# A change to a kernel

A Trainium2 kernel in raw Bass. Each change is traced through the code before it is run; then its result is given, and at the end why.

## The inputs

From the reference program:

~~~python
kernel_name = 'mk_gps_d1_gnn_r8_7016b1'
~~~

The reference program's inputs, by name, type and shape:

~~~text
x: float32 [6250, 256]
src: int32 [200000]
dst: int32 [200000]
L0_gnn_mask_embed: float32 [256]
L0_gnn_Wl: float32 [3, 256, 256]
L0_gnn_Wr: float32 [3, 256, 256]
L0_gnn_b: float32 [3, 256]
L0_gnn_gamma: float32 [3, 256]
L0_gnn_beta: float32 [3, 256]
L0_gnn_rmean: float32 [3, 256]
L0_gnn_rvar: float32 [3, 256]
L0_mix_wq: float32 [256, 256]
L0_mix_wk: float32 [256, 256]
L0_mix_wv: float32 [256, 256]
L0_mix_wo: float32 [256, 256]
L0_mix_bo: float32 [256]
L0_mix_ln_k_g: float32 [64]
L0_mix_ln_k_b: float32 [64]
L0_mix_ln_v_g: float32 [64]
L0_mix_ln_v_b: float32 [64]
L0_ffn_gate_w: float32 [256, 16]
L0_ffn_gate_b: float32 [16]
L0_ffn_w1: float32 [16, 256, 512]
L0_ffn_b1: float32 [16, 512]
L0_ffn_w2: float32 [16, 512, 256]
L0_ffn_b2: float32 [16, 256]
L0_ffn_gamma: float32 [256]
L0_ffn_beta: float32 [256]
~~~

## The kernel

This version passes the check below. Parts that the changes do not touch are left out, as marked.

~~~python
from contextlib import ExitStack, contextmanager
import concourse.bass as bass
from concourse import mybir
F32, F32R, BF16 = mybir.dt.float32, mybir.dt.float32r, mybir.dt.bfloat16
I32 = mybir.dt.int32
U32 = mybir.dt.uint32
ALU = mybir.AluOpType
ACT = mybir.ActivationFunctionType
X_AXIS = mybir.AxisListType.X
P = 128
N, D, EDGES, LAYERS = 6250, 256, 200000, 3
HALVES = D // P
# ... lines 13 to 20 left out
GROUP = 8
QUADS = 4
ECHUNKS = -(-EDGES // P)
ITERS = -(-ECHUNKS // (GROUP * QUADS))
# ... lines 25 to 31 stand in the diff
BATCHES = 12
SLOTS = 4
HEADS, HEAD = 4, 64
E, FF = 16, 512
# ... lines 36 to 41 left out
    def sem(name):
        taken.append(nc.alloc_semaphore(name))
        return taken[-1]
# ... lines 45 to 49 left out
        self.eng, self.sem, self.base, self.k, self.at = eng, sem, 0, 0, 0
# ... lines 51 to 59 left out
class Count:
# ... lines 61 to 64 left out
    def value(self, times=1, over=1):
# ... lines 66 to 71 left out
def after(eng, sem, count, times=1, over=1):
    v = count.value(times, over)
# ... lines 74 to 84 left out
class StepCount:
    def __init__(self, eng, sem, per, first):
        self.eng, self.sem, self.per, self.first = eng, sem, per, first
    def begin(self, t):
        self.at, self.k = (t + -self.first).value(times=self.per), 0
# ... lines 90 to 95 left out
    def finish(self):
        if self.k < self.per:
            self.eng.sem_inc(self.sem, self.per - self.k)
def rows(ap):
    return ap[0:FULL * P, :].rearrange("(t p) w -> p t w", p=P)
def index_stage(nc, mem, src, dst):
    with ExitStack() as ctx:
        sb = lambda n, s, d: ctx.enter_context(nc.sbuf_tensor(n, s, d))
        sem = ctx.enter_context(stage_semaphores(nc))
        s_sb, d_sb = sb("src_rows", [P, ETILES, P], I32), sb("dst_rows", [P, ETILES, P], I32)
# ... lines 106 to 111 stand in the diff
        rrows, rcols = rest // P, rest % P
        with nc.Block() as block:
            @block.sync
            def _(sp):
                sp.dma_start(mem.cf[:], mem.cf_dram).then_inc(const_in, 16)
                sp.dma_start(mem.ci[:], mem.ci_dram).then_inc(const_in, 16)
                sp.wait_ge(cleared, 2)
                for t, a in ((s_sb, src), (d_sb, dst)):
                    sp.dma_start(t[:, 0:full, :], a[0:full * P * P].rearrange("(i q p) -> q i p", q=P, p=P)).then_inc(loaded, 16)
                    sp.dma_start(t[0:rrows, full, :], a[full * P * P:full * P * P + rrows * P].rearrange("(q p) -> q p", p=P)).then_inc(loaded, 16)
                    sp.dma_start(t[rrows:rrows + 1, full, 0:rcols], a[EDGES - rcols:EDGES].rearrange("(q p) -> q p", q=1)).then_inc(loaded, 16)
                sp.wait_ge(moved, 1)
                for k in range(4):
                    m = FULL // 4
                    sp.dma_start(mem.xk[:, k * m:(k + 1) * m, :], rows(mem.x)[:, k * m:(k + 1) * m, :]).then_inc(x_in, 16)
                sp.dma_start(mem.xk[0:TAIL, FULL, :], mem.x[FULL * P:N, :]).then_inc(x_in, 16)
# ... lines 128 to 133 stand in the diff
            def _(pool):
                nc.gpsimd.memset(mem.zeros[:], 0.0)
                nc.gpsimd.memset(mem.minus_half[:], -0.5)
                nc.gpsimd.memset(mem.xk[:, FULL, :], 0.0).then_inc(moved, 1)
            @block.vector
            def _(dve):
                step = Steps(dve, own)
                nc.vector.memset(s_sb[:, full, :], 0).then_inc(cleared, 1)
# ... lines 142 to 147 stand in the diff
                step(nc.vector.tensor_scalar(s_sb[:], s_sb[:], P - 1, TILE_BITS + COL_BITS, ALU.bitwise_and, ALU.logical_shift_left))
                step(nc.vector.tensor_tensor(a2[:], a2[:], a3[:], ALU.bitwise_or))
                step(nc.vector.tensor_tensor(a2[:], a2[:], d_sb[:], ALU.bitwise_or))
                step(nc.vector.tensor_tensor(s_sb[:], s_sb[:], a2[:], ALU.bitwise_or))
                step(nc.vector.tensor_tensor(s_sb[:, full, :], s_sb[:, full, :], mem.pad_and, ALU.bitwise_and))
                nc.vector.tensor_tensor(s_sb[:, full, :], s_sb[:, full, :], mem.pad_or, ALU.bitwise_or).then_inc(cells_ready, 1)
                for i in range(ETILES):
                    if i % 4 == 0:
# ... lines 156 to 163 stand in the diff
                    if i % 4 == 3 or i == ETILES - 1:
                        last.then_inc(flipped, 1)
def mix_stage(nc, mem, w):
    with ExitStack() as ctx:
        sb = lambda n, s, d: ctx.enter_context(nc.sbuf_tensor(n, s, d))
        sem = ctx.enter_context(stage_semaphores(nc))
        bank, h, xk, ident = mem.bank, mem.h, mem.xk, mem.ident
# ... lines 171 to 199 left out
        with nc.Block() as block:
            @block.sync
            def _(sp):
# ... lines 203 to 206 left out
                for b in range(P // HEAD):
                    for k, n in enumerate(("ln_v_g", "ln_v_b")):
# ... lines 209 to 212 left out
            def _(pe):
# ... lines 214 to 233 left out
                def add(u):
                    tail = u.n is None and u.c == FULL
                    r, j = TAIL if tail else P, u.slot(2)
                    after(pe, kvn_ready, u + 1)
                    for a in range(HALVES):
                        nc.tensor.matmul(bank[7][:, a * V:a * V + P + 1], kvn[0:r, j, HALVES + a, 0:P], kvn[0:r, j, a, :],
                                         start=False, stop=tail, skip_group_check=True)
                        last = nc.tensor.matmul(bank[7][:, K_COL + a:K_COL + a + 1], kvn[0:r, j, a, 0:P], kvn[0:r, j, a, P:P + 1],
                                                start=False, stop=tail, skip_group_check=True)
                    last.then_inc(kv_added, 1)
                pe.wait_ge(zero_kv, 3)
                def step(t):
                    if (t + 2).exists(TILES):
                        flip(t + 2)
                    if (t + 1).exists(TILES):
                        product(t + 1)
                    if (t + -2).exists(TILES):
                        add(t + -2)
                first_pass(pe, step)
                pe.wait_ge(k_sum_ready, 1)
                for a in range(HALVES):
                    last = nc.tensor.matmul(bank[2][:, a * P:(a + 1) * P], k_sum[:, a, :], ident, start=True, stop=True)
# ... lines 256 to 266 left out
                def flip_again(u):
                    after(pe, xs2, u + 1)
                    after(pe, xt2, u + -1)
                    for a in range(HALVES):
                        last = nc.tensor.transpose(bank[3 + u.slot(2)][:, a * P:(a + 1) * P], xs[:, u.slot(4), a * P:(a + 1) * P], ident)
# ... lines 272 to 280 left out
                def step(t):
                    if (t + 1).exists(TILES):
                        flip_again(t + 1)
                    if t.exists(TILES):
                        mix(t)
                second_pass(pe, step)
            @block.scalar
            def _(act):
                act.wait_ge(w_in, 64)
                act.wait_ge(b_in, 16 * B_LOADS)
                for c in range(CHUNKS):
                    dest = mem.counts[c * CELL_CHUNK:(c + 1) * CELL_CHUNK].rearrange("(p s) -> p s", p=P)
                    act.dma_start(dest[:, 0:TILES * CHUNK].rearrange("p (r m) -> p r m", r=7),
                                  mem.zeros[:].rearrange("p (r m) -> p r m", r=1).to_broadcast([P, 7, 7 * CHUNK])).then_inc(mem.counts_zeroed, 16)
# ... lines 295 to 301 stand in the diff
                def flip_out(u):
                    after(act, xs_flipped, u + 1)
                    after(act, kv_ps, u + -1)
# ... lines 305 to 309 left out
                def step(t):
                    if (t + 2).exists(TILES):
                        flip_out(t + 2)
                        keep(t + 2)
                    if (t + 1).exists(TILES):
                        square(t + 1)
# ... lines 316 to 318 left out
                def again(u):
                    after(act, fl2, u + -3)
                    nc.scalar.copy(xs[:, u.slot(4), :], h[:, u.value(), :]).then_inc(xs2, 1)
# ... lines 322 to 325 left out
                def step(t):
                    if (t + 2).exists(TILES):
                        again(t + 2)
                    if (t + 1).exists(TILES):
                        out(t + 1)
# ... lines 331 to 338 left out
                def step(t):
                    if t.exists(TILES):
                        after(pool, head_var, t + 1)
                        power(nc, mem, hs[:, t.slot(4), :], 2 * HEADS).then_inc(head_rstd, 1)
                first_pass(pool, step)
            @block.vector
            def _(dve):
# ... lines 346 to 362 left out
                def normalise(u):
# ... lines 364 to 366 left out
                    nc.vector.tensor_scalar(xs[:, u.slot(4), :], xk[:, t, :], mean[:, bass.ds(t, 1)], rstd[:, bass.ds(t, 1)], ALU.subtract, ALU.mult).then_inc(xs_ready, 1)
                def scale(u):
# ... lines 369 to 372 left out
                    nc.vector.tensor_tensor(kvn[:, u.slot(2), :, 0:P].rearrange("p b (h d) -> p b h d", d=HEAD),
                                            blocks(kv_bank[u.slot(4)][:, :]), factor, ALU.mult).then_inc(kvn_ready, 1)
                def step(t):
                    own_step.begin(t)
                    if (t + 3).exists(TILES):
                        normalise(t + 3)
                    v = hs[:, t.slot(4), :]
                    if t.exists(TILES):
                        after(dve, sq_ready, t + 1)
                        own_step.issue(nc.vector.tensor_reduce(v, sq[:, t.slot(2), :].rearrange("p (g d) -> p g d", d=HEAD), X_AXIS, ALU.add))
                    if (t + -1).exists(TILES):
                        scale(t + -1)
                    if t.exists(TILES):
                        dve.wait_ge(own_tiles, own_step.at + own_step.k)
                        nc.vector.tensor_scalar(v, v, 1.0 / HEAD, EPS, ALU.mult, ALU.add).then_inc(head_var, 1)
                    own_step.finish()
# ... lines 389 to 404 left out
                for r, a in blocks:
                    last = nc.vector.scalar_tensor_tensor(out=kvb[r, a, r], in0=k_shift[r, :], scalar=v_part[r, a:a + 1], in1=kvb[r, a, r], op0=ALU.mult, op1=ALU.add)
# ... lines 407 to 410 left out
                nc.vector.tensor_scalar(kvb[:], kvb[:], 1.0 / N, None, ALU.mult).then_inc(kvb_ready, 1)
# ... lines 412 to 419 left out
                def step(t):
                    if t.exists(TILES):
                        after(dve, mixed, t + 1)
                        x = xk[:, t.value(), :]
                        nc.vector.tensor_tensor(x, bank[5 + t.slot(2)][:, 0:D], x, ALU.add).then_inc(mix_read, 1)
                second_pass(dve, step)
def ln_rows(nc, dve, step, stats, mean, rstd, tmp, var_ready, rstd_ready, width=D):
# ... lines 427 to 429 left out
    step(nc.vector.tensor_scalar(mean[:], mean[:], 0.5, None, ALU.mult))
    step(nc.vector.tensor_tensor(tmp[:], tmp[:], tmp[:], ALU.mult))
    step(nc.vector.tensor_tensor(rstd[:], v_e, v_o, ALU.add))
    step(nc.vector.tensor_scalar(tmp[:], tmp[:], 0.25, EPS, ALU.mult, ALU.add))
    nc.vector.scalar_tensor_tensor(out=rstd[:], in0=rstd[:], scalar=1.0 / width, in1=tmp[:], op0=ALU.mult, op1=ALU.add).then_inc(var_ready, 1)
# ... lines 435 to 437 left out
def scatter_stage(nc, mem):
    with ExitStack() as ctx:
        sb = lambda n, s, d: ctx.enter_context(nc.sbuf_tensor(n, s, d))
        sem = ctx.enter_context(stage_semaphores(nc))
        bank = mem.bank
        key_rows, key_bits = sb("key_rows", [P, GROUP * P], I32), sb("key_bits", [P, GROUP * P], BF16)
        masked = sb("key_masked", [P, GROUP * P], I32)
        dup_f, dup_in = sb("dup_mask_f", [P, GROUP * P], F32), sem("dup_mask_in")
        dup_mask = sb("dup_mask", [P, GROUP * P], BF16)
        equal = sb("equal", [P, 4, GROUP * P], BF16)
        value = sb("cell_value", [P, QUADS, GROUP], F32)
        earlier, is_dup = sb("earlier", [P, QUADS, GROUP], F32), sb("is_dup", [P, QUADS, GROUP], I32)
        cell = sb("cell_slot", [P, QUADS, GROUP], I32)
        lane, tile_no, bits_a, bits_b = (sb(n, [P, ETILES * P], F32 if n[:1] == "d" else I32) for n in ("dst_lane", "dst_tile", "bits_a", "bits_b"))
        iota = sb("iota_f", [P, P], F32)
        hot_lane, hot_tile = sb("hot_lane", [P, QUADS, GROUP, P], BF16), sb("hot_tile", [P, QUADS, GROUP, TILES], BF16)
        bias15 = sb("bias15", [P, 1], F32)
        keys_in, bits_ready, own, cleared = sem("keys_in"), sem("bits_ready"), sem("scatter_own"), sem("hot_cleared")
# ... lines 456 to 462 stand in the diff
        with nc.Block() as block:
            @block.sync
            def _(sp):
                rows4 = mem.cells_dram[0:ITERS * GQ * P].rearrange("(n q m) -> n q m", q=QUADS, m=GROUP * P)
                sp.dma_start(dup_f[:], mem.dup_mask_dram).then_inc(dup_in, 16)
                sp.dma_start(rows(mem.xm_dram), mem.xk[:, 0:FULL, :]).then_inc(xm_out, 16)
                sp.dma_start(mem.xm_dram[FULL * P:N, :], mem.xk[0:TAIL, FULL, :]).then_inc(xm_out, 16)
                sp.dma_start(mem.h[0:1, 0, :], mem.mask_embed.rearrange("(o d) -> o d", o=1)).then_inc(xm_out, 16)
                slots = mem.slot_rows.rearrange("(p t) d -> p (t d)", p=P)
                whole = XT * D // (7 * CHUNK)
                sp.dma_start(slots[:, 0:whole * 7 * CHUNK].rearrange("p (r m) -> p r m", r=whole),
                             mem.zeros[:].rearrange("p (r m) -> p r m", r=1).to_broadcast([P, whole, 7 * CHUNK])).then_inc(xm_out, 16)
                sp.dma_start(slots[:, whole * 7 * CHUNK:], mem.zeros[:, 0:XT * D - whole * 7 * CHUNK]).then_inc(xm_out, 16)
                with sp.Fori(0, ITERS) as n:
                    sp.wait_ge(masked_done, n + CREDIT)
                    for q in range(QUADS):
                        sp.dma_start(key_rows[32 * q:32 * q + 32, :], rows4[n][q].partition_broadcast(32)).then_inc(keys_in, 16)
# ... lines 480 to 495 stand in the diff
                pe.sem_inc(hots_used, CREDIT)
                pe.wait_ge(cleared, 5)
                nc.tensor.matmul(deg_ps, hot_lane[:, 2, 0, :], hot_tile[:, 2, 0, :], start=True, stop=False, skip_group_check=True)
                def degrees(q):
                    for i in range(GROUP):
                        last = nc.tensor.matmul(deg_ps, hot_lane[:, q, i, :], hot_tile[:, q, i, :], start=False, stop=False, skip_group_check=True)
                    last.then_inc(hots_used, 1)
                with pe.Fori(0, ITERS) as n:
                    pe.wait_ge(bits_ready, n + 1)
                    for q in range(QUADS):
                        for i in range(GROUP):
                            k = GROUP * q + i
# ... lines 508 to 513 left out
                        pe.wait_ge(hots, QUADS * n + q + 1)
                        degrees((q + 2) % QUADS)
                pe.wait_ge(hots, QUADS * ITERS + 1)
                degrees(2)
                pe.wait_ge(hots, QUADS * ITERS + 2)
                degrees(3)
                nc.tensor.matmul(deg_ps, hot_lane[:, 3, 0, :], mem.zero_bf[:, 0:TILES], start=False, stop=True, skip_group_check=True).then_inc(deg_done, 1)
            @block.scalar
            def _(act):
                act.sem_inc(equals, 2)
                act.wait_ge(cleared, 5)
                with act.Fori(0, ITERS) as n:
                    for q in range(QUADS):
                        act.wait_ge(retired, QUADS * n + q + 1)
                        for i in range(GROUP):
                            k = GROUP * q + i
                            act.wait_ge(dots, GQ * n + k + 1 + CREDIT)
                            act.wait_ge(dups, GQ * n + k + 1)
                            nc.scalar.activation(equal[:, k % 4, :], pair(k), ACT.Relu, bias=bias15[:], scale=2.0,
                                                 accum_out=value[:, q, i:i + 1]).then_inc(equals, 1)
            @block.vector
# ... lines 535 to 541 stand in the diff
                nc.vector.memset(hot_tile[:, 2:4], 0.0).then_inc(cleared, 1)
                nc.vector.memset(mem.zero_bf[:], 0.0).then_inc(cleared, 1)
                nc.vector.memset(bias15[:], -15.0).then_inc(cleared, 1)
# ... lines 545 to 554 left out
                with dve.Fori(0, ITERS) as n:
                    step.loop(n, QUADS)
                    dve.wait_ge(keys_in, 64 * n + 64)
                    nc.vector.tensor_tensor(masked[:], key_rows[:], mem.bit_mask.to_broadcast([P, GROUP * P]), ALU.bitwise_and).then_inc(masked_done, 1)
                    dve.wait_ge(masked_done, n + 1 + CREDIT)
                    dve.wait_ge(dots, GQ * n + CREDIT)
                    nc.vector.tensor_scalar(key_bits[:], masked[:], 0.0, 0.5, ALU.not_equal, ALU.subtract).then_inc(bits_ready, 1)
                    for q in range(QUADS):
                        for i in range(GROUP):
                            k = GROUP * q + i
                            dve.wait_ge(equals, GQ * n + k + 3)
                            nc.vector.scalar_tensor_tensor(out=equal[:, k % 4, 0:(i + 1) * P], in0=equal[:, k % 4, 0:(i + 1) * P], scalar=1.0,
                                                           in1=dup_mask[:, (GROUP - 1 - i) * P:], op0=ALU.mult, op1=ALU.mult,
                                                           accum_out=earlier[:, q, i:i + 1]).then_inc(dups, 1)
                        cols = bass.ds(n * GQ + q * GROUP, GROUP)
                        dve.wait_ge(hots_used, QUADS * n + q + CREDIT)
                        flat = lambda t, m: t[:, cols].rearrange("p (g o) -> p g o", o=1).to_broadcast([P, GROUP, m])
                        row = lambda m: iota[:, 0:m].rearrange("p (o j) -> p o j", o=1).to_broadcast([P, GROUP, m])
                        nc.vector.tensor_tensor(hot_lane[:, q], flat(lane, P), row(P), ALU.is_equal)
                        nc.vector.tensor_tensor(hot_tile[:, q], flat(tile_no, TILES), row(TILES), ALU.is_equal).then_inc(hots, 1)
                        dve.wait_ge(dups, GQ * n + GROUP * q + GROUP + 4)
                        dve.wait_ge(retired, QUADS * n + q + 1)
# ... lines 577 to 583 stand in the diff
                step(nc.vector.reduce_max(mem.top[:, 0:1], mem.rdeg[:], X_AXIS))
                nc.vector.reciprocal(mem.rdeg[:], mem.rdeg[:])
def largest_degree(nc, mem):
    with ExitStack() as ctx:
        flipped, topped = (ctx.enter_context(nc.semaphore(n)) for n in ("top_flipped", "topped"))
        with nc.Block() as block:
            @block.tensor
            def _(pe):
                nc.tensor.transpose(mem.bank[0][0:1, 0:P], mem.top[:, 0:1], mem.ident).then_inc(flipped, 1)
            @block.vector
            def _(dve):
                dve.wait_ge(flipped, 1)
                nc.vector.reduce_max(mem.top[0:1, 1:2], mem.bank[0][0:1, 0:P], X_AXIS).then_inc(topped, 1)
                dve.wait_ge(topped, 1)
                nc.vector.tensor_copy(mem.top_int[0:1, 0:1], mem.top[0:1, 1:2])
def gnn_layer(nc, mem, layer, g):
    with ExitStack() as ctx:
        sb = lambda n, s, d: ctx.enter_context(nc.sbuf_tensor(f"{n}_{layer}", s, d))
        new_sem = ctx.enter_context(stage_semaphores(nc))
        sem = lambda n: new_sem(f"{n}_{layer}")
        bank, h, hi, lo = mem.bank, mem.h, mem.h_hi, mem.h_lo
# ... lines 605 to 608 left out
        landed = [sem(f"counts_in{k}") for k in range(SLOTS)]
# ... lines 610 to 612 left out
        with nc.Block() as block:
            @block.sync
            def _(sp):
                def load(n, b):
                    s0, m = batch_tiles(b)
                    k = b % SLOTS
                    if isinstance(n, int) and n == CHUNKS:
                        cells = mem.counts[CHUNKS * CELL_CHUNK:(CHUNKS + 1) * CELL_CHUNK].rearrange("(p s j) -> p s j", p=P, j=CHUNK)[:, s0:s0 + m, 0:P]
                        dest = mem.slot[k][:, 0:m * P].rearrange("p (s j) -> p s j", j=P)
                    else:
                        cells = mem.counts[0:CHUNKS * CELL_CHUNK].rearrange("(n p s) -> n p s", n=CHUNKS, p=P)[n][:, s0 * CHUNK:(s0 + m) * CHUNK]
                        dest = mem.slot[k][:, 0:m * CHUNK]
                    sp.dma_start(dest.bitcast(F32), cells).then_inc(landed[k], 16)
# ... lines 626 to 629 left out
                for i, name in enumerate(("rvar", "gamma", "b", "rmean", "beta")):
# ... lines 631 to 643 left out
            def _(pe):
                pe.sem_inc(z_ps, CREDIT)
# ... lines 646 to 671 left out
                def chunk(n, width, ty):
                    tiles = width // P
                    pe.wait_ge(agg_out, HALVES * n + CREDIT)
                    for b in range(BATCHES):
                        s0, m = batch_tiles(b)
                        pe.wait_ge(split, (s0 + m - 1) // 7 + 1)
                        pe.wait_ge(landed[b % SLOTS], 16 * (BATCHES // SLOTS) * n + 16 * (b // SLOTS + 1))
# ... lines 679 to 728 left out
            def _(dve):
                step = Steps(dve, own)
                dve.sem_inc(z_read, 2)
                dve.sem_inc(agg_out, CREDIT)
# ... lines 733 to 752 left out
                def finish(n, i, t):
# ... lines 754 to 756 left out
                    nc.vector.scalar_tensor_tensor(out=z1, in0=z[:, D:2 * D], scalar=mem.rdeg[:, bass.ds(t, 1)], in1=z1,
                                                   op0=ALU.mult, op1=ALU.add).then_inc(z_read, 1)
# ... lines 759 to 771 left out
def router_stage(nc, mem, f):
    with ExitStack() as ctx:
        sb = lambda n, s, d: ctx.enter_context(nc.sbuf_tensor(n, s, d))
        sem = ctx.enter_context(stage_semaphores(nc))
        bank, h = mem.bank, mem.h
# ... lines 777 to 784 left out
        counts, counts_i, ends = sb("e_counts", [P, E], F32), sb("e_counts_i", [P, E], I32), sb("e_ends", [P, E], F32)
        room, w_e = xm[:].rearrange("p t d -> p (t d)"), E * 2 * TILES
        before, place, keep = (room[:, k * w_e:(k + 1) * w_e].rearrange("p (e m) -> p e m", e=E) for k in range(3))
# ... lines 788 to 795 left out
        with nc.Block() as block:
# ... lines 797 to 809 left out
            def _(pe):
                pe.sem_inc(flipped, CREDIT)
# ... lines 812 to 851 left out
            def _(dve):
                step = Steps(dve, own)
                dve.sem_inc(logit_read, CREDIT)
# ... lines 855 to 862 left out
                def normalise(j, n, t):
                    dve.wait_ge(flipped, 2 * n + CREDIT)
                    nc.vector.tensor_scalar(xs[:, j, :], h[:, t, :], mem.mean[:, bass.ds(t, 1)], mem.rstd[:, bass.ds(t, 1)], ALU.subtract, ALU.mult).then_inc(xs_ready, 1)
# ... lines 866 to 931 left out
def dispatch_stage(nc, mem, f):
    with ExitStack() as ctx:
        sb = lambda n, s, d: ctx.enter_context(nc.sbuf_tensor(n, s, d))
        sem = ctx.enter_context(stage_semaphores(nc))
        xs, where = sb("dispatch_rows", [P, 4, D], F32), sb("dispatch_slot", [P, 4, 2], I32)
        ready, turn = sem("dispatch_ready"), sem("dispatch_turn")
        sent = [sem(f"dispatch_sent{j}") for j in range(4)]
        with nc.Block() as block:
# ... lines 940 to 945 left out
            def _(dve):
                def prepare(u):
# ... lines 948 to 950 left out
                    nc.vector.tensor_copy(where[:, j, :], mem.slots[:, t, :]).then_inc(ready, 1)
                four_steps(dve, 0, FULL, 4, prepare)
            @block.gpsimd
            def _(pool):
                def send(u):
# ... lines 956 to 958 left out
                    pool.sem_inc(turn, 1)
                    for k in range(2):
                        pool.indirect_dma_start(out=mem.slot_rows, out_offset=bass.IndirectOffsetOnAxis(ap=where[0:r, j, k:k + 1], axis=0),
                                                in_=xs[0:r, j, :], in_offset=None).then_inc(sent[j], 16)
# ... lines 963 to 965 left out
def expert_stage(nc, mem):
    with ExitStack() as ctx:
        sb = lambda n, s, d: ctx.enter_context(nc.sbuf_tensor(n, s, d))
        sem = ctx.enter_context(stage_semaphores(nc))
        bank = mem.bank
# ... lines 971 to 985 left out
        with nc.Block() as block:
            @block.sync
            def _(sp):
                for j in range(4):
                    sp.dma_start(xs[:, j, :], load_v[j]).then_inc(x_in[j], 16)
                def step(t):
                    if (t + 6).exists(XT) and (t + 2).exists(XT):
                        after(sp, flipped, t + 3)
                        j = (t + 6).slot(4)
                        sp.dma_start(xs[:, j, :], load_v[(t + 6).value()]).then_inc(x_in[j], 16)
                    if (t + -1).exists(XT):
                        after(sp, y_ready, t)
                        j = (t + -1).slot(2)
                        sp.dma_start(store_v[(t + -1).value()], y[:, j, :]).then_inc(y_out[j], 16)
# ... lines 1000 to 1003 left out
            def _(pe):
                pe.wait_ge(mem.b1_in, 16)
                nc.tensor.transpose(bank[7][:, 0:E * FT], mem.b1_rows[:], mem.ident[0:E * FT, 0:E * FT]).then_inc(b1_flipped, 1)
# ... lines 1007 to 1039 left out
                def step(t):
                    if (t + 2).exists(XT):
                        rows_flip(t + 2)
                    if (t + 1).exists(XT):
                        first_product(t + 1)
                    if t.exists(XT):
                        hidden_flip(t)
                    if (t + -1).exists(XT):
                        second_product(t + -1)
# ... lines 1049 to 1067 left out
                def step(t):
                    if (t + 2).exists(XT):
                        rows_out(t + 2)
                    if t.exists(XT):
                        hidden_out(t)
                    if (t + -1).exists(XT):
                        result_out(t + -1)
# ... lines 1075 to 1091 left out
                def step(t):
                    if (t + 1).exists(XT):
                        hidden_keep(t + 1)
                    if t.exists(XT):
                        hidden_out(t)
                run(dve, step)
def combine_stage(nc, mem, f, out):
    with ExitStack() as ctx:
        sb = lambda n, s, d: ctx.enter_context(nc.sbuf_tensor(n, s, d))
        sem = ctx.enter_context(stage_semaphores(nc))
        bank, h = mem.bank, mem.h
        gamma, beta, b2 = sb("ffn_gamma", [P, D], F32), sb("ffn_beta", [P, D], F32), sb("ffn_b2", [E, D], F32)
        rows_in, where = sb("gathered", [P, 4, 2, D], F32), sb("gather_slot", [P, 4, 2], I32)
# ... lines 1105 to 1116 left out
        with nc.Block() as block:
            @block.sync
            def _(sp):
# ... lines 1120 to 1123 left out
                def step(t):
                    u = t + -1
                    if not u.exists(TILES):
                        return
                    after(sp, res_ready, u + 1)
                    if u.n is None and u.c == FULL:
                        sp.dma_start(out[FULL * P:N, :], res[0:TAIL, u.slot(4), :]).then_inc(stored[u.slot(4)], 16)
                    else:
                        sp.dma_start(out_v[u.value()], res[:, u.slot(4), :]).then_inc(stored[u.slot(4)], 16)
# ... lines 1133 to 1136 left out
            def _(pool):
                def gather(u):
# ... lines 1139 to 1141 left out
                    pool.sem_inc(turn, 1)
                    for k in range(2):
                        pool.indirect_dma_start(out=rows_in[0:r, j, k, :], out_offset=None, in_=mem.slot_out,
                                                in_offset=bass.IndirectOffsetOnAxis(ap=where[0:r, j, k:k + 1], axis=0)).then_inc(gathered[j], 16)
                def step(t):
                    if (t + 3).exists(TILES):
                        gather(t + 3)
                    if t.exists(TILES):
                        after(pool, var_ready, t + 1)
                        power(nc, mem, mv[:, t.slot(2), 1:2], 1).then_inc(rstd_ready, 1)
                run(pool, step)
            @block.tensor
            def _(pe):
                pe.wait_ge(in_b, 48)
                def flip(u):
                    after(pe, weigh_ready, u + 1)
                    after(pe, wT_ready, u + -1)
                    nc.tensor.transpose(bank[u.slot(2)][0:E, 0:P], wrow[:, u.slot(4), :], mem.ident).then_inc(w_flipped, 1)
# ... lines 1160 to 1163 left out
                def step(t):
                    if (t + 2).exists(TILES):
                        flip(t + 2)
                    if (t + 1).exists(TILES):
                        bias(t + 1)
                run(pe, step)
            @block.scalar
            def _(act):
                act.wait_ge(offset_ready, 1)
                def step(t):
                    u = t + 2
                    if not u.exists(TILES):
                        return
                    after(act, res_ready, u + -3)
                    nc.scalar.activation(acc[:, u.slot(4), :], h[:, u.value(), :], ACT.Identity, scale=mem.rstd[:, bass.ds(u.value(), 1)],
                                         bias=offset[:, bass.ds(u.value(), 1)]).then_inc(acc_set, 1)
                    after(act, w_flipped, u + 1)
                    after(act, bias_ps, u + -1)
                    nc.scalar.copy(wT[:, u.slot(2), :], bank[u.slot(2)][0:E, 0:P]).then_inc(wT_ready, 1)
                run(act, step)
            @block.vector
            def _(dve):
                nc.vector.scalar_tensor_tensor(out=offset[:], in0=mem.mean[:], scalar=-1.0, in1=mem.rstd[:], op0=ALU.mult, op1=ALU.mult).then_inc(offset_ready, 1)
                own_step = StepCount(dve, own, 7, FIRST)
                dve.wait_ge(in_b, 48)
                def ask(u):
# ... lines 1190 to 1192 left out
                    nc.vector.tensor_copy(where[:, u.slot(4), :], mem.slots[:, t, :]).then_inc(where_ready, 1)
                def step(t):
                    own_step.begin(t)
                    if (t + 3).exists(TILES):
                        ask(t + 3)
                    u, now, before = t + -1, t.exists(TILES), (t + -1).exists(TILES)
                    a, b, r = acc[:, t.slot(4), :], norm[:, u.slot(4), :], res[:, u.slot(4), :]
                    m, old = mv[:, t.slot(2), :], mv[:, u.slot(2), :]
                    def add(k):
                        return nc.vector.scalar_tensor_tensor(out=a, in0=rows_in[:, t.slot(4), k, :], scalar=mem.gates[:, k, bass.ds(t.value(), 1)],
                                                              in1=a, op0=ALU.mult, op1=ALU.add)
                    if now:
                        after(dve, acc_set, t + 1)
                        after(dve, gathered[t.slot(4)], t + 4, times=32, over=4)
                        own_step.issue(add(0))
                    if before:
                        after(dve, rstd_ready, u + 1)
                        own_step(nc.vector.tensor_scalar(b, acc[:, u.slot(4), :], old[:, 0:1], old[:, 1:2], ALU.subtract, ALU.mult))
                    if now:
                        if not before:
                            own_step.eng.wait_ge(own, own_step.at + own_step.k)
                        own_step.issue(add(1))
                    if before:
                        own_step(nc.vector.tensor_tensor(b, b, gamma[:], ALU.mult))
                    if now:
                        if not before:
                            own_step.eng.wait_ge(own, own_step.at + own_step.k)
                        after(dve, bias_ps, t + 1)
                        nc.vector.tensor_tensor(a, a, bank[2 + t.slot(2)][:, 0:D], ALU.add).then_inc(rows_done, 1)
                    if before:
                        own_step(nc.vector.tensor_tensor(b, b, beta[:], ALU.add))
                    if now:
                        after(dve, rows_done, t + 1)
                        own_step.issue(nc.vector.bn_stats(st[:, t.slot(2), :], a))
                    if before:
                        after(dve, stored[u.slot(4)], u, times=16, over=4)
                        nc.vector.tensor_tensor(r, b, h[:, u.value(), :], ALU.add).then_inc(res_ready, 1)
                    if now:
                        dve.wait_ge(own, own_step.at + own_step.k)
                        dve.sem_inc(aggr_turn, 1)
                        own_step(nc.vector.bn_aggr(m, st[:, t.slot(2), :]))
                        nc.vector.tensor_scalar(m[:, 1:2], m[:, 1:2], EPS, None, ALU.add).then_inc(var_ready, 1)
                    own_step.finish()
# ... lines 1236 to 1238 left out
def program(nc, a, out, stage=9):
    mem = Memory()
    with ExitStack() as ctx:
        sb = lambda n, s, d: ctx.enter_context(nc.sbuf_tensor(n, s, d))
        mem.psum = ctx.enter_context(nc.psum_tensor("psum", [P, 8 * 512], F32))
        mem.bank = [mem.psum[:, k * 512:(k + 1) * 512] for k in range(8)]
        mem.h = sb("h", [P, TILES, D], F32)
        mem.cf = sb("const_f", [P, 3 * P + 1], F32)
        mem.ident, mem.iota, mem.tri = (mem.cf[:, k * P:(k + 1) * P] for k in range(3))
        mem.minus_half = sb("minus_half", [P, 1], F32)
        mem.valid = mem.cf[:, 3 * P:3 * P + 1]
        mem.rdeg, mem.top, mem.top_int = sb("rdeg", [P, TILES], F32), sb("top", [P, 2], F32), sb("top_int", [P, 1], I32)
        mem.x, mem.mask_embed, mem.cf_dram, mem.ci_dram = a["x"], a["L0_gnn_mask_embed"], a["const_f"][:, 0:3 * P + 1], a["const_i"]
# ... lines 1252 to 1257 stand in the diff
        mem.counts_zeroed = ctx.enter_context(nc.semaphore("counts_zeroed"))
# ... lines 1259 to 1267 stand in the diff
            mem.dup_mask_dram = a["const_f"][:, 3 * P + 1:]
            index_stage(nc, mem, a["src"], a["dst"])
# ... lines 1270 to 1278 left out
        with ExitStack() as late:
# ... lines 1280 to 1283 left out
            mem.gates, mem.weigh, mem.slots = sbl("gates", [P, 2, TILES], F32), sbl("weigh", [P, TILES, E], F32), sbl("slots", [P, TILES, 2], I32)
            mem.tile_expert, mem.rank_i = sbl("tile_expert", [1, XT], I32), sbl("rank_i", [P, E], I32)
# ... lines 1286 to 1315 left out
def constants(np):
    p = np.arange(P)
    ident = np.eye(P, dtype=np.float32)
    iota = np.broadcast_to(p.astype(np.float32), (P, P))
    tri = (p[:, None] < p[None, :]).astype(np.float32)
# ... lines 1321 to 1331 stand in the diff
    import numpy as np
    import concourse.bacc as bacc
    from concourse.bass_utils import run_bass_kernel_spmd
    nc = bacc.Bacc("TRN2", target_bir_lowering=False, num_devices=1)
    arrays, a = {}, {}
    for name, value in list({k: inputs[k] for k in INPUTS}.items()) + list(constants(np).items()):
        value = np.ascontiguousarray(value)
        arrays[f"in_{name}"] = value
        a[name] = nc.dram_tensor(f"in_{name}", value.shape, mybir.dt.from_np(value.dtype), kind="ExternalInput").ap()
    out = nc.dram_tensor("out_rows", (N, D), F32, kind="ExternalOutput").ap()
    program(nc, a, out)
    return run_bass_kernel_spmd(nc, [arrays], core_ids=[0]).results[0]["out_rows"]
~~~

## The check

Each version is built for the chip and then run in the instruction-level simulator with its race detector on. The run must end, and the outputs must be finite and agree with the reference within bounds. A version can fail by a data race, a semaphore race, a deadlock, NaN or inf, wrong values, a read of memory that it has not written, or a refusal by the build. The simulator fills memory that was never written with NaN and refuses most reads of bytes that still belong to an earlier tile.

## Change 1, to the kernel above

~~~diff
--- before.py
+++ after.py
@@ -25,7 +25,10 @@
 ECOLS = ITERS * GROUP * QUADS
 ETILES = -(-ECOLS // P)
 DUMMY = (CHUNKS + 1) * CELL_CHUNK
-CELLS = DUMMY + 2 * GROUP * P
+DUMMY_PAD = DUMMY + QUADS * GROUP * P
+CELLS = DUMMY_PAD + GROUP * P
+LANDED = 16 * GROUP
+START = 16
 TAG = 0x20000000
 CREDIT = 1
 EXACT = 4096
@@ -106,6 +109,11 @@
         a2, a3 = sb("cell_tile", [P, ETILES, P], I32), sb("cell_chunk", [P, ETILES, P], I32)
         cleared, loaded, own, cells_ready = sem("edges_cleared"), sem("edges_loaded"), sem("index_own"), sem("cells_ready")
         stored, flipped, const_in = sem("cells_stored"), sem("cells_flipped"), sem("const_in")
+        ends = sb("chunk_ends", [P, 2, ETILES], F32)
+        per_tile = P // GROUP
+        top, low = sb("group_top", [ETILES, per_tile], F32), sb("group_low", [ETILES, per_tile], F32)
+        clash, clash_i = sb("group_clash", [ETILES, per_tile], F32), sb("group_clash_i", [ETILES, per_tile], I32)
+        ends_ready, ends_flipped, clash_ready, clash_out, clash_in = (sem(n) for n in ("ends_ready", "ends_flipped", "clash_ready", "clash_out", "clash_in"))
         x_in, moved, pool_set = sem("x_in"), sem("x_pad_set"), sem("pool_set")
         full = EDGES // (P * P)
         rest = EDGES - full * P * P
@@ -128,6 +136,11 @@
                 sp.wait_ge(cells_ready, 1)
                 store = mem.cells_dram.rearrange("(i q p) -> q i p", q=P, p=P)
                 sp.dma_start(store, s_sb[:]).then_inc(stored, 16)
+                sp.wait_ge(clash_ready, 1)
+                sp.dma_start(mem.waits_dram.rearrange("(i r) -> i r", r=per_tile), clash_i[:]).then_inc(clash_out, 16)
+                sp.wait_ge(clash_out, 16)
+                sp.dma_start(mem.landed_before[:], mem.waits_dram.rearrange("(o m) -> o m", o=1)).then_inc(clash_in, 16)
+                sp.wait_ge(clash_in, 16)
                 sp.wait_ge(stored, 16)
                 sp.wait_ge(x_in, 80)
             @block.gpsimd
@@ -142,6 +155,9 @@
                 nc.vector.memset(d_sb[:, full, :], 0).then_inc(cleared, 1)
                 dve.wait_ge(const_in, 32)
                 dve.wait_ge(loaded, 96)
+                nc.vector.tensor_reduce(ends[:, 0, :], d_sb[:], X_AXIS, ALU.max)
+                step(nc.vector.tensor_reduce(ends[:, 1, :], d_sb[:], X_AXIS, ALU.min))
+                dve.sem_inc(ends_ready, 1)
                 nc.vector.tensor_scalar(a2[:], s_sb[:], PART_BITS, COL_BITS, ALU.logical_shift_right, ALU.logical_shift_left)
                 nc.vector.tensor_scalar(a3[:], d_sb[:], COL_BITS, PART_BITS + TILE_BITS + COL_BITS, ALU.logical_shift_right, ALU.logical_shift_left)
                 nc.vector.tensor_scalar(d_sb[:], d_sb[:], CHUNK - 1, TAG, ALU.bitwise_and, ALU.bitwise_or)
@@ -156,8 +172,19 @@
                         dve.wait_ge(flipped, i // 4 + 1)
                     nc.vector.tensor_scalar(mem.cell_col[:, i * P:(i + 1) * P], mem.bank[i // 4][:, (i % 4) * P:(i % 4 + 1) * P].bitcast(I32),
                                             TAG, None, ALU.bitwise_xor)
+                dve.wait_ge(ends_flipped, 1)
+                chunks = lambda k: mem.bank[5][0:ETILES, k * P:(k + 1) * P].rearrange("i (r g) -> i r g", g=GROUP)
+                nc.vector.memset(clash[:], 1.0)
+                nc.vector.tensor_reduce(top[:], chunks(0), X_AXIS, ALU.max)
+                step(nc.vector.tensor_reduce(low[:], chunks(1)[:, :, 1:], X_AXIS, ALU.min))
+                step(nc.vector.tensor_tensor(clash[:, 1:], top[:, 0:per_tile - 1], low[:, 1:], ALU.is_ge))
+                nc.vector.tensor_scalar(clash_i[:], clash[:], float(LANDED), float(START), ALU.mult, ALU.add).then_inc(clash_ready, 1)
             @block.tensor
             def _(pe):
+                pe.wait_ge(ends_ready, 1)
+                for k in range(2):
+                    last = nc.tensor.transpose(mem.bank[5][0:ETILES, k * P:(k + 1) * P], ends[:, k, :], mem.ident)
+                last.then_inc(ends_flipped, 1)
                 pe.wait_ge(cells_ready, 1)
                 for i in range(ETILES):
                     last = nc.tensor.transpose(mem.bank[i // 4][:, (i % 4) * P:(i % 4 + 1) * P], s_sb[:, i, :].bitcast(F32), mem.ident)
@@ -295,7 +322,7 @@
                 dest = mem.counts[CHUNKS * CELL_CHUNK:(CHUNKS + 1) * CELL_CHUNK].rearrange("(p s j) -> p s j", p=P, j=CHUNK)
                 act.dma_start(dest[:, 0:28, 0:P], mem.zeros[:].rearrange("p (s j) -> p s j", j=P)).then_inc(mem.counts_zeroed, 16)
                 act.dma_start(dest[:, 28:TILES, 0:P], mem.zeros[:, 0:21 * P].rearrange("p (s j) -> p s j", j=P)).then_inc(mem.counts_zeroed, 16)
-                act.dma_start(mem.counts[DUMMY:DUMMY + 2 * GROUP * P].rearrange("(p s) -> p s", p=P), mem.zeros[:, 0:2 * GROUP]).then_inc(mem.counts_zeroed, 16)
+                act.dma_start(mem.counts[DUMMY:CELLS].rearrange("(p s) -> p s", p=P), mem.zeros[:, 0:(CELLS - DUMMY) // P]).then_inc(mem.counts_zeroed, 16)
                 def keep(u):
                     after(act, xs_ready, u + 1)
                     nc.scalar.copy(h[:, u.value(), :], xs[:, u.slot(4), :]).then_inc(act_h, 1)
@@ -456,7 +483,8 @@
         dots, equals, dups, cells_set, retired, hots, hots_used = (
             sem(n) for n in ("dots", "equals", "dups", "cells_set", "groups_retired", "hots", "hots_used"))
         own_turns, own_turns_pool = sem("own_turns"), sem("own_turns_pool")
-        scattered, deg_done, masked_done, xm_out = sem("scattered"), sem("deg_done"), sem("masked_done"), sem("xm_out")
+        deg_done, masked_done, xm_out = sem("deg_done"), sem("masked_done"), sem("xm_out")
+        scattered = [sem(f"scattered{q}") for q in range(QUADS)]
         GQ = GROUP * QUADS
         pair = lambda k: mem.psum[:, 2 * (k % 2) * 512:(2 * (k % 2) + 2) * 512]
         deg_ps = bank[4][:, 0:TILES]
@@ -480,16 +508,28 @@
                 sp.wait_ge(xm_out, 16 * 5)
             @block.gpsimd
             def _(pool):
+                starts = list(range(QUADS)) + [QUADS - 1] * GROUP
+                for k, q in enumerate(starts):
+                    pool.dma_start(mem.starts_dram[k:k + 1], mem.zeros[0:1, k:k + 1]).then_inc(scattered[q], 16)
                 pool.wait_ge(mem.counts_zeroed, 16 * (CHUNKS + 3))
+                def add(index, amount, landed):
+                    pool.indirect_dma_start(out=mem.counts_2d, out_offset=bass.IndirectOffsetOnAxis(ap=index, axis=0),
+                                            in_=amount, in_offset=None, compute_op=ALU.add).then_inc(landed, 16)
+                for q in range(QUADS):
+                    pool.wait_ge(scattered[q], START + (LANDED if q == QUADS - 1 else 0))
                 with pool.Fori(0, ITERS) as n:
                     for q in range(QUADS):
+                        before = scattered[(q - 1) % QUADS]
                         pool.wait_ge(cells_set, QUADS * n + q + 1)
+                        landed = pool.value_load(mem.landed_before[0:1, bass.ds(QUADS * n + q, 1)], min_val=START, max_val=START + LANDED)
+                        pool.wait_ge(before, LANDED * n + landed)
                         pool.sem_inc(own_turns_pool, 1)
-                        for i in range(GROUP):
-                            pool.indirect_dma_start(out=mem.counts_2d, out_offset=bass.IndirectOffsetOnAxis(ap=cell[:, q, i:i + 1], axis=0),
-                                                    in_=value[:, q, i:i + 1], in_offset=None, compute_op=ALU.add).then_inc(scattered, 16)
-                        pool.wait_ge(scattered, 16 * GROUP * (QUADS * n + q + 1))
+                        for i in range(1, GROUP):
+                            add(cell[:, q, i:i + 1], value[:, q, i:i + 1], scattered[q])
+                        pool.wait_ge(before, LANDED * n + (START + LANDED))
                         pool.sem_inc(retired, 1)
+                        add(cell[:, q, 0:1], value[:, q, 0:1], scattered[q])
+                pool.wait_ge(scattered[QUADS - 1], START + LANDED * (ITERS + 1))
             @block.tensor
             def _(pe):
                 pe.sem_inc(dots, CREDIT)
@@ -535,7 +575,7 @@
             def _(dve):
                 step = Steps(dve, own)
                 dve.sem_inc(dups, 4)
-                dve.sem_inc(retired, 4)
+                dve.sem_inc(retired, 3)
                 dve.sem_inc(masked_done, CREDIT)
                 dve.sem_inc(hots, 2)
                 nc.vector.memset(hot_lane[:, 2:4], 0.0).then_inc(cleared, 1)
@@ -577,7 +617,7 @@
                         nc.vector.tensor_copy(cell[:, q, :], cc[:, cols])
                         step(nc.vector.tensor_scalar(is_dup[:, q, :], earlier[:, q, :], 0.0, None, ALU.is_gt))
                         dve.sem_inc(own_turns, 1)
-                        nc.vector.copy_predicated(cell[:, q, :], is_dup[:, q, :], mem.dummy).then_inc(cells_set, 1)
+                        nc.vector.copy_predicated(cell[:, q, :], is_dup[:, q, :], mem.dummy[:, q * GROUP:(q + 1) * GROUP]).then_inc(cells_set, 1)
                 step.end(QUADS, ITERS)
                 dve.wait_ge(deg_done, 1)
                 step(nc.vector.tensor_scalar(mem.rdeg[:], deg_ps, 1.0, None, ALU.max))
@@ -1252,6 +1292,8 @@
         mem.counts_2d = nc.dram_tensor("counts", [CELLS, 1], F32).ap()
         mem.counts = mem.counts_2d.rearrange("n o -> (n o)")
         mem.cells_dram = nc.dram_tensor("cells", [ETILES * P * P], I32).ap()
+        mem.waits_dram = nc.dram_tensor("landed_before_rows", [ETILES * P // GROUP], I32).ap()
+        mem.starts_dram = nc.dram_tensor("starts", [QUADS + GROUP], F32).ap()
         mem.slot_rows = nc.dram_tensor("slot_rows", [XT * P, D], F32).ap()
         mem.slot_out = nc.dram_tensor("slot_out", [XT * P, D], F32).ap()
         mem.xm_dram = nc.dram_tensor("x_mix", [N, D], F32).ap()
@@ -1259,9 +1301,10 @@
         with ExitStack() as early:
             sbe = lambda n, s, d: early.enter_context(nc.sbuf_tensor(n, s, d))
             mem.xk = sbe("x_keep", [P, TILES, D], F32)
-            mem.ci = sbe("const_i", [P, 1 + GROUP + 2 * P], I32)
-            mem.bit_mask, mem.dummy = mem.ci[:, 0:1], mem.ci[:, 1:1 + GROUP]
-            mem.pad_and, mem.pad_or = (mem.ci[:, 1 + GROUP + k * P:1 + GROUP + (k + 1) * P] for k in range(2))
+            mem.ci = sbe("const_i", [P, 1 + QUADS * GROUP + 2 * P], I32)
+            mem.bit_mask, mem.dummy = mem.ci[:, 0:1], mem.ci[:, 1:1 + QUADS * GROUP]
+            mem.pad_and, mem.pad_or = (mem.ci[:, 1 + QUADS * GROUP + k * P:1 + QUADS * GROUP + (k + 1) * P] for k in range(2))
+            mem.landed_before = sbe("landed_before", [1, ETILES * P // GROUP], I32)
             mem.zeros = sbe("zeros", [P, 7 * CHUNK], F32)
             mem.zero_bf = sbe("zero_bf", [P, P], BF16)
             mem.cell_col = sbe("cell_col", [P, ETILES * P], I32)
@@ -1321,11 +1364,11 @@
     dup = np.concatenate([np.ones((P, (GROUP - 1) * P), np.float32), tri.T], axis=1)
     const_f = np.ascontiguousarray(np.concatenate([ident, iota, tri, (p < TAIL)[:, None], dup], axis=1), dtype=np.float32)
     bit = (np.uint32(1) << (p % 32).astype(np.uint32)).view(np.int32)[:, None]
-    dummy = DUMMY + np.arange(GROUP)[None, :] * P + p[:, None]
+    dummy = DUMMY + np.arange(QUADS * GROUP)[None, :] * P + p[:, None]
     edge = (ETILES - 1) * P * P + np.arange(P * P).reshape(P, P)
     pad = edge >= EDGES
     pad_and = np.where(pad, 0, -1)
-    pad_or = np.where(pad, (DUMMY + GROUP * P + (edge - EDGES) % (GROUP * P)) | TAG, 0)
+    pad_or = np.where(pad, (DUMMY_PAD + (edge - EDGES) % (GROUP * P)) | TAG, 0)
     const_i = np.ascontiguousarray(np.concatenate([bit, dummy, pad_and, pad_or], axis=1).astype(np.int32))
     return {"const_f": const_f, "const_i": const_i}
 def kernel(**inputs):
~~~

### Trace

1. The diff, hunk by hunk.
- Constants: `DUMMY_PAD`, larger `CELLS`, `LANDED` = 128, `START` = 16.
- `index_stage` allocation: `ends`, `top`, `low`, `clash`, `clash_i`, five semaphores.
- SP in that stage: `clash_i` to `waits_dram` to `landed_before`.
- DVE: two reductions of `d_sb`, and later the clash arithmetic from bank 5. PE: two transposes into bank 5.
- `mix_stage`: the zeroing of the dummy range is resized.
- `scatter_stage`: `scattered` becomes four semaphores.
- Pool: 12 start DMAs, a loaded threshold, chunks 1..7 before the full wait, chunk 0 after it.
- DVE: `retired` starts at 3; `mem.dummy` is sliced by q.
- Memory and `constants`: two DRAM tensors, `landed_before`, wider `const_i`, new dummy and pad indices.

2. Sizes. ECHUNKS = 1563, ITERS = 49, ECOLS = 1568, ETILES = 13. There are 196 groups; `waits_dram` has 13*128/8 = 208 entries. `const_i` has 1+32+128+128 columns on both sides. The dummy range is 32*128 + 8*128 = 5120 elements, and the zeroing writes 128 partitions of 40, exactly `DUMMY:CELLS`. SBUF growth is about 1 KiB, with the full total not printed.

3. Are `ends` formed from written and stable data? `full` = 12, rest = 3392, rrows = 26, rcols = 64. Tile 12 of `d_sb` is memset before the loads, and DVE waits for `loaded` 96. `step(...)` follows the second reduction before `d_sb` is overwritten. The body of `Steps` is left out; a plain call is likely issue plus wait, as `own_step.issue` beside explicit waits suggests for `StepCount`. VectorE is strict FIFO, so the first reduction is not later than the second. `ends_ready` is raised after that. Destinations below 6250 are exact in fp32.

4. PE reads `ends[:, k, :]`, [128,13], and `ident`; DVE waited `const_in` 32 before `ends_ready`, which carries to PE. The outputs are partitions 0..12 of bank 5, columns 0..255. The cell transposes use banks 0..3 only. DVE waits `ends_flipped`, carried by the second transpose; matmuls complete in order. The Trainium skill (PSUM page) states that clearing written bits does not clear data, so the first transpose survives the second. Each DVE reduction takes one PSUM input. There is no bank conflict and no cycle: DVE raises `ends_ready` before `cells_ready`, in PE's order.

5. Clash arithmetic. `chunks(k)` is [13,16,8]; `top` is the maximum of all eight chunks, `low` the minimum of chunks 1..7. The stepped `low` drains the memset and `top` before the comparison; the comparison is stepped before `clash_i` reads. `clash[:,0]` is 1, and others compare group G-1 with G in the same tile. Results are 16 or 144. SP waits `clash_ready`, waits for the DRAM write, reads back and waits again. Entry i*16+r is group 16i+r, and cell columns follow i*128+chunk, so `QUADS*n+q` names the right entry; its maximum 195 lies within 208.

6. Can G's chunks 1..7 meet a cell of a live earlier add? Live adds at that point belong only to G-1, because chunk 0 of G-1 was issued after G-2 had landed. With threshold 16, max dst of G-1 is below min dst of G's chunks 1..7, so no real cell is shared, whether or not edges are sorted. Duplicates go to dummy slots by q, distinct between neighbouring groups. Pads occupy only group 195, 704 distinct places; their dst of 0 forces `top >= low` and the threshold 144. Chunk 0 goes after G-1 landed, and within one group cells are unique as `is_dup` makes them. The DMA page's warning about an accumulate beside another access of the same bytes is therefore met.

7. Semaphore values. Starts give `scattered[0..2]` 16 and `scattered[3]` 16*9 = 144; all are waited for.
- n=0, q=0: waits `scattered[3]` for 144, twice; both met. Seven adds, `retired` +1, chunk 0.
- n=0, q=1: if the low value were loaded, a loose wait 16 on `scattered[0]`, observed earlier; full wait 144 = 16+128, all eight adds of group 0.
- n=24, q=0: loose 128*24+16 = 3088 on `scattered[3]`. Group 91 brought it there and was fully waited for before chunk 0 of group 92. The full wait 3216 equals every increment issued through group 95.
- n=48, q=3: full wait 6288 on `scattered[2]`, group 194.
- End: `scattered[3]` to 16+128*50 = 6416; issued 144+49*128 = 6416.
Could the loose wait be met by mixed partial completions? It is already met before the newer adds on that semaphore are issued. The full waits equal the whole issued count, so the shared-semaphore warning of the DMA page does not bite.

8. `retired`. Now Pool raises it during G once G-1 has landed; after that it is G+4. ACT and DVE in group G' wait for G'+1. G'=3 needs Pool's inc at group 0, which needs only `cells_set` 1. For G'=4 the value 5 comes in group 1, after group 0 landed, so `value[:,0]` and `cell[:,0]` are free. In general G' needs Pool at G'-3, with G'-4 landed. No cycle: Pool at G'-3 needs DVE only through that group.

9. Pool neighbours. `landed_before` is written before the stage boundary and lives in `early`. The value bounds [16,144] match. After the last wait, `sem_inc(retired)` stands before chunk 0, like `own_turns_pool` before the others. No quad's `value` is overwritten before its chunk 0 lands, by step 8.

10. Start DMAs write 12 separate DRAM words from `zeros`, memset in `index_stage`. The destination slice is one-dimensional, [1], the source [1,1]: same element count. Whether the builder demands equal rank is not printed; the Trainium skill does not say.

11. Weighing. The riskiest new access is the overlap of G's chunks 1..7 with G-1's accumulates. It is closed by the `is_ge` comparison and the full wait before chunk 0. What remains is builder acceptance of the small start DMAs and the loaded threshold. The forecast is a pass.

Verdict before the run: it passes the check (chance of passing: 80 in 100).

### Result

The version passed the check.

## Why change 1 passed

A near version failed with a semaphore race:

~~~text
SemaphoreRace: Pool (I-1448) waits for semaphore $119 scattered1 >= 129, which can be met by Pool (I-1405) (incremented it to 144) and also by Pool (I-1428) (incremented it to 256): on hardware the wait may pass after either.
~~~

From that version to this one:

~~~diff
--- before.py
+++ after.py
@@ -29,4 +29,5 @@
 CELLS = DUMMY_PAD + GROUP * P
 LANDED = 16 * GROUP
+START = 16
 TAG = 0x20000000
 CREDIT = 1
@@ -178,5 +179,5 @@
                 step(nc.vector.tensor_reduce(low[:], chunks(1)[:, :, 1:], X_AXIS, ALU.min))
                 step(nc.vector.tensor_tensor(clash[:, 1:], top[:, 0:per_tile - 1], low[:, 1:], ALU.is_ge))
-                nc.vector.tensor_scalar(clash_i[:], clash[:], float(LANDED - 1), 1.0, ALU.mult, ALU.add).then_inc(clash_ready, 1)
+                nc.vector.tensor_scalar(clash_i[:], clash[:], float(LANDED), float(START), ALU.mult, ALU.add).then_inc(clash_ready, 1)
             @block.tensor
             def _(pe):
@@ -508,23 +509,26 @@
             @block.gpsimd
             def _(pool):
+                starts = list(range(QUADS)) + [QUADS - 1] * GROUP
+                for k, q in enumerate(starts):
+                    pool.dma_start(mem.starts_dram[k:k + 1], mem.zeros[0:1, k:k + 1]).then_inc(scattered[q], 16)
                 pool.wait_ge(mem.counts_zeroed, 16 * (CHUNKS + 3))
                 def add(index, amount, landed):
                     pool.indirect_dma_start(out=mem.counts_2d, out_offset=bass.IndirectOffsetOnAxis(ap=index, axis=0),
                                             in_=amount, in_offset=None, compute_op=ALU.add).then_inc(landed, 16)
-                for i in range(GROUP):
-                    add(mem.dummy[:, i:i + 1], mem.zeros[:, 0:1], scattered[QUADS - 1])
+                for q in range(QUADS):
+                    pool.wait_ge(scattered[q], START + (LANDED if q == QUADS - 1 else 0))
                 with pool.Fori(0, ITERS) as n:
                     for q in range(QUADS):
                         before = scattered[(q - 1) % QUADS]
                         pool.wait_ge(cells_set, QUADS * n + q + 1)
-                        landed = pool.value_load(mem.landed_before[0:1, bass.ds(QUADS * n + q, 1)], min_val=1, max_val=LANDED)
+                        landed = pool.value_load(mem.landed_before[0:1, bass.ds(QUADS * n + q, 1)], min_val=START, max_val=START + LANDED)
                         pool.wait_ge(before, LANDED * n + landed)
                         pool.sem_inc(own_turns_pool, 1)
                         for i in range(1, GROUP):
                             add(cell[:, q, i:i + 1], value[:, q, i:i + 1], scattered[q])
-                        pool.wait_ge(before, LANDED * n + LANDED)
+                        pool.wait_ge(before, LANDED * n + (START + LANDED))
                         pool.sem_inc(retired, 1)
                         add(cell[:, q, 0:1], value[:, q, 0:1], scattered[q])
-                pool.wait_ge(scattered[QUADS - 1], LANDED * (ITERS + 1))
+                pool.wait_ge(scattered[QUADS - 1], START + LANDED * (ITERS + 1))
             @block.tensor
             def _(pe):
@@ -1290,4 +1294,5 @@
         mem.cells_dram = nc.dram_tensor("cells", [ETILES * P * P], I32).ap()
         mem.waits_dram = nc.dram_tensor("landed_before_rows", [ETILES * P // GROUP], I32).ap()
+        mem.starts_dram = nc.dram_tensor("starts", [QUADS + GROUP], F32).ap()
         mem.slot_rows = nc.dram_tensor("slot_rows", [XT * P, D], F32).ap()
         mem.slot_out = nc.dram_tensor("slot_out", [XT * P, D], F32).ap()
~~~

The place where this could most easily break is Pool's data-dependent wait, `pool.wait_ge(before, LANDED * n + landed)`, made while the previous group's adds are in flight.

The near version wrote 1 for "no clash", so at n=1, q=2 it waited for `scattered1 >= 129`. The group of n=0 had brought that semaphore to 128. The eight adds of n=1 carry it from 128 to 256, and any of them landing first can meet 129. The message names the increments to 144 and to 256, likely the first and the last of those adds. Its rule, which comes from the message, is that a wait must not be meetable by different increments that nothing orders: an increment that the wait does not count is safe when it is ordered after the wait or after the increments that the wait counts.

In this version the start DMAs add 16 before the loop. The low value from `float(LANDED), float(START)` is then 16, and at n=1, q=2 the wait is for 144. That is exactly 16+128, everything posted before the new adds and already observed by an earlier full wait. The high value gives 272, the whole issued count.

The low wait therefore proves nothing about the previous group. Safety of the memory comes from `ALU.is_ge`, which picks the high value wherever destination ranges may meet, and from `START + LANDED` before chunk 0.

On a chip. No chip run of this version is shown, and a pass in the simulator leaves that open.

The trace in hindsight. The forecast was right. Step 7 decided it: it asked whether partial completions could meet the loose wait, and found it already met by increments waited for earlier. Step 6 closed the memory side through the destination ranges, and step 8 the reuse of `value` and `cell`. Recounted: 3216, 6288 and 6416 hold, as do the 704 pads in group 195. One example in step 7 is false: n=24, q=0 is group 96, the first of tile 6, where `clash[:, 0]` stays 1 as step 5 says, so its loaded value is always 144 and its first wait is for 3216, never a loose 3088. The argument stands for groups that can load 16, such as n=1, q=2. Step 3 rested on the left-out body of `Steps`. Step 10 left open whether the builder takes the start DMA's [1] destination with a [1,1] source; the pass settles that, along with the loaded threshold. Step 2's unprinted SBUF total is settled too.

To carry over. When a wait's threshold is loaded at run time and several DMAs raise the semaphore, check for every value it can take that each increment it does not count is ordered after the wait or after the increments it counts; a point partway through a batch of unordered increments in flight fails this. Then check separately what keeps the memory apart when the low value is taken.
